# A change to a kernel

A Trainium2 kernel in raw Bass. Each change is traced through the code before it is run; then its result is given, and at the end why.

## The inputs

The reference program's inputs, by name, type and shape:

~~~text
L0_attn_x: float32 [1, 2048, 256]
L0_attn_w_aq: float32 [4, 4, 256, 128]
L0_attn_w_ak: float32 [4, 256, 128]
L0_attn_w_av: float32 [4, 256, 128]
L0_attn_w_ao: float32 [4, 4, 128, 256]
L0_ffn_w_cls: float32 [64, 256]
L0_ffn_bias: float32 [64]
L0_ffn_w_gate_up: float32 [32, 256, 256]
L0_ffn_w_down: float32 [32, 128, 256]
~~~

## The kernel

This version passes the check below. Parts that the changes do not touch are left out, as marked.

~~~python
from contextlib import ExitStack
import numpy as np
import concourse.bass as bass
from concourse import mybir
F32 = mybir.dt.float32
F32R = mybir.dt.float32r
F16 = mybir.dt.float16
BF16 = mybir.dt.bfloat16
I16 = mybir.dt.int16
U32 = mybir.dt.uint32
ALU = mybir.AluOpType
ACT = mybir.ActivationFunctionType
AX = mybir.AxisListType.X
P = 128
T, M = 2048, 256
NT = T // P
MC = M // P
E, Z, K, CAP = 32, 32, 8, 128
EZ = E + Z
FF = 128
G, H, D = 4, 4, 128
SLOT_SUB = 8
SLOT_HI = CAP // SLOT_SUB
EG = P // SLOT_HI
NG = E // EG
HALF = NT // 2
ROWS_IN, ROWS_OUT, AHEAD = 12, 8, 10
FETCH = 4
RESIDENT = 20
COMBINED = (0, 1, 2, 4)
SCATTERED = [e for e in range(E) if e not in COMBINED]
SUMS = 3
SUM_OF = [n % SUMS for n in range(len(SCATTERED))]
PAIR = 2 * P
SUM_AT = [10 + m for m in range(NT)]
ON_ACT = tuple(range(2, NT, 4))
ROW = M + E
ROWS_DRAM = T + P
EPS_LN, EPS_W, SCALE_W = 1e-5, 1e-20, 1.5
NOT_CHOSEN = 1000.0
class Steps:
    def __init__(self, eng, sem):
        self.eng, self.sem, self.n = eng, sem, 0
    def __call__(self, ins):
        ins.then_inc(self.sem, 1)
        self.n += 1
    def done(self):
        self.eng.wait_ge(self.sem, self.n)
class Signals:
    def __init__(self, nc, ctx):
        self.nc, self.ctx, self.of = nc, ctx, {}
    def __call__(self, name):
        if name not in self.of:
            self.of[name] = self.ctx.enter_context(self.nc.semaphore(f"ffn_{name}"))
        return self.of[name]
    def numbers(self):
        nums = sorted(s.num for s in self.of.values())
        assert nums == list(range(nums[0], nums[-1] + 1))
        return range(nums[0], nums[-1] + 1)
def constants(nc, ctx, x, x_in, x_loaded):
    def sb(name, shape, dt):
        return ctx.enter_context(nc.sbuf_tensor(name, shape, dt))
# ... lines 63 to 65 left out
    c["before"] = before = sb("before", [P, P], BF16)
# ... lines 67 to 77 left out
    made = ctx.enter_context(nc.semaphore("const_made"))
    with nc.Block() as block:
        @block.sync
        def _(sp):
            for q in range(4):
                ts = slice(q * NT // 4, (q + 1) * NT // 4)
                sp.dma_start(x[:, ts, :], x_in.rearrange("(t p) m -> p t m", p=P)[:, ts, :]).then_inc(x_loaded[q], 16)
        @block.gpsimd
        def _(pool):
            step = Steps(pool, made)
            step(pool.memset(ident[:, :], 0.0))
            step(pool.memset(ident16[:, :], 0.0))
            step(pool.memset(away16[:, :], 0.0))
            step(pool.memset(before[:, :], 1.0))
            step(pool.memset(future[:, :], 0.0))
            step(pool.memset(own[:, :], 1.0))
            step(pool.memset(own16[:, :], 1.0))
            step(pool.memset(same_hi[:, :], 0.0))
            step(pool.memset(ones16[:, :], 1.0))
            step(pool.memset(zeros[:, :], 0.0))
            step(pool.iota(iota_hi[:, :, :], [[SLOT_SUB, SLOT_HI], [0, NT]], base=0, channel_multiplier=0,
                           allow_small_or_imprecise_dtypes=True))
            step(pool.iota(iota_lo[:, :, :], [[1, SLOT_SUB], [0, NT]], base=0, channel_multiplier=0,
                           allow_small_or_imprecise_dtypes=True))
            step(pool.iota(token[:, :], [[P, NT]], base=1, channel_multiplier=1,
                           allow_small_or_imprecise_dtypes=True))
            step(pool.iota(spare[:, :], [[0, 1]], base=T + 1, channel_multiplier=1,
                           allow_small_or_imprecise_dtypes=True))
            step.done()
            for t, one in ((ident, 1.0), (ident16, 1.0), (away16, -NOT_CHOSEN)):
                step(pool.affine_select(out=t[:, :], in_=t[:, :], compare_op=ALU.not_equal, fill=one,
                                        base=0, pattern=[[-1, P]], channel_multiplier=1))
            step(pool.affine_select(out=before[:, :], in_=before[:, :], compare_op=ALU.is_gt, fill=0.0,
                                    base=0, pattern=[[1, P]], channel_multiplier=-1))
            step(pool.affine_select(out=future[:, :], in_=future[:, :], compare_op=ALU.is_ge, fill=-1e30,
                                    base=0, pattern=[[-1, P]], channel_multiplier=1))
            for t in (own, own16):
                step(pool.affine_select(out=t[:, :], in_=t[:, :], compare_op=ALU.is_ge, fill=0.0,
                                        base=0, pattern=[[-SLOT_HI, EG]], channel_multiplier=1))
            step.done()
            for t in (own, own16):
                step(pool.affine_select(out=t[:, :], in_=t[:, :], compare_op=ALU.is_ge, fill=0.0,
                                        base=SLOT_HI - 1, pattern=[[SLOT_HI, EG]], channel_multiplier=-1))
            for e in range(EG):
                step(pool.affine_select(out=same_hi[:, :], in_=same_hi[:, :], compare_op=ALU.not_equal, fill=1.0,
                                        base=-SLOT_HI * e, pattern=[[-1, SLOT_HI]], channel_multiplier=1))
                step.done()
    return c
def ffn(nc, n, c, sem, x, x_loaded, w, out):
    top = ExitStack()
    def sb(name, shape, dt, ctx=top):
        return ctx.enter_context(nc.sbuf_tensor(f"{n}_{name}", shape, dt))
    row_dram = nc.dram_tensor(f"{n}_row_dram", (ROWS_DRAM, ROW), F32, kind="Internal").ap()
    acc_dram = [nc.dram_tensor(f"{n}_acc_dram{a}", (ROWS_DRAM, M), F32, kind="Internal").ap() for a in range(SUMS)]
    token_rows = row_dram[0:T, :].rearrange("(t p) m -> p t m", p=P)
    token_acc = [acc_dram[a][0:T, :].rearrange("(t p) m -> p t m", p=P) for a in range(SUMS)]
    with top:
        xt_bank = [top.enter_context(nc.psum_tensor(f"{n}_xt{i}", [P, 512], F32)) for i in range(2)]
        lg = top.enter_context(nc.psum_tensor(f"{n}_lg", [P, NT, EZ], F32))
        slot_bank = [top.enter_context(nc.psum_tensor(f"{n}_slot{i}", [P, 512], F32)) for i in range(2)]
        gu_bank = [top.enter_context(nc.psum_tensor(f"{n}_gu{i}", [P, 512], F32)) for i in range(2)]
# ... lines 139 to 142 left out
        wd = sb("wd", [P, RESIDENT, M], F32)
        rows = sb("rows", [P, ROWS_IN, ROW], F32)
        rows_t = sb("rows_t", [P, 2, MC, CAP], F32)
        gate = sb("gate", [P, 2, CAP], F32)
        act_t = sb("act_t", [P, 2, CAP], F32)
        ys = sb("ys", [P, ROWS_OUT, M], F32)
        lo16 = sb("lo16", [P, E, NT], I16)
        hi16 = sb("hi16", [P, E, NT], I16)
# ... lines 151 to 156 left out
        filler = sb("filler", [P, EG], F32)
        factor = sb("factor", [P, NT], F32)
        primed = sb("primed", [P, 1], F32)
        tok = sb("tok", [P, EG], F32)
# ... lines 161 to 176 left out
        early.close()
        yc = sb("yc", [P, len(COMBINED), 2, M], F32R)
        hot = sb("hot", [P, 2, len(COMBINED), PAIR], F32R)
        acc = sb("acc", [P, SUMS, NT, M], F32)
        w_loaded, step_v, var_ready, root_done, scale_ready = map(
            sem, ("w_loaded", "step_v", "var_ready", "root_done", "scale_ready"))
        xn_act, xn_dve, xn_stored, xt_banked, xt_copied = map(
            sem, ("xn_act", "xn_dve", "xn_stored", "xt_banked", "xt_copied"))
        cls_banked, cls_copied, logits_ready, shifted, exp_done = map(
            sem, ("cls_banked", "cls_copied", "logits_ready", "shifted", "exp_done"))
        mask_ready, rank_ready, pos_read, score_ready, score_stored, factor_ready = map(
            sem, ("mask_ready", "rank_ready", "pos_read", "score_ready", "score_stored", "factor_ready"))
        group_ready, picked_ready, spread_ready, slots_banked, slots_ready = map(
            sem, ("group_ready", "picked_ready", "spread_ready", "slots_banked", "slots_ready"))
        spare_zeroed = sem("spare_zeroed")
        acc_zeroed = sem("acc_zeroed")
        exp_primed = sem("exp_primed")
        kept_warm = sem("kept_warm")
        fetched = [sem(f"fetched{i}") for i in range(E // FETCH)]
        rt_banked, rt_copied, gu_banked, silu_done, act_ready, y_banked, y_done = map(
            sem, ("rt_banked", "rt_copied", "gu_banked", "silu_done", "act_ready", "y_banked", "y_done"))
        acc_loaded = [[sem(f"acc{a}_loaded{q}") for q in range(4)] for a in range(SUMS)]
        x_added = [sem(f"x_added{a}") for a in range(SUMS)]
        iota_made, lo_done, marked, sum_banked, sum_added = map(
            sem, ("iota_made", "lo_done", "marked", "sum_banked", "sum_added"))
        stored = sem("stored")
        gathered = [top.enter_context(nc.semaphore(f"{n}_gathered{i}")) for i in range(ROWS_IN)]
        scattered = [top.enter_context(nc.semaphore(f"{n}_scattered{i}")) for i in range(SUMS)]
        def landed(n):
            return 16 * SUM_OF[:n + 1].count(SUM_OF[n])
        def combined(e):
            return sum(c <= e for c in COMBINED)
        def xn_by_act(tiles):
            return sum(t < tiles for t in ON_ACT)
        def wait_xn(eng, tiles):
            if xn_by_act(tiles):
                eng.wait_ge(xn_act, xn_by_act(tiles))
            eng.wait_ge(xn_dve, tiles - xn_by_act(tiles))
        block = top.enter_context(nc.Block())
        @block.sync
        def _(sp):
            sp.dma_start(wcls_raw[:, :], w["cls"]).then_inc(w_loaded, 16)
            sp.dma_start(bias[:, :], w["bias"].rearrange("(a n) -> a n", a=1).to_broadcast([P, EZ])).then_inc(w_loaded, 16)
            sp.dma_start(row_dram[T:T + P, :], c["zeros"][:, :]).then_inc(spare_zeroed, 16)
            def fetch(i):
                es = slice(i * FETCH, (i + 1) * FETCH)
                to = slice(i * FETCH % RESIDENT, i * FETCH % RESIDENT + FETCH)
                if i * FETCH >= RESIDENT:
                    sp.wait_ge(y_banked, (i + 1) * FETCH - RESIDENT)
                sp.dma_start(wgu[:, to].rearrange("p e c f -> p (e c) f"),
                             w["gate_up"][es].rearrange("e (c p) f -> p (e c) f", p=P)).then_inc(fetched[i], 16)
                sp.dma_start(wd[:, to], w["down"][es].rearrange("e p m -> p e m")).then_inc(fetched[i], 16)
            fetch(0)
            for a in range(SUMS):
                sp.dma_start(acc_dram[a].rearrange("(p t) m -> p t m", p=P),
                             c["zeros"][:, 0:M].unsqueeze(1).to_broadcast([P, ROWS_DRAM // P, M])).then_inc(acc_zeroed, 16)
            for q in range(4):
                ts = slice(q * NT // 4, (q + 1) * NT // 4)
                wait_xn(sp, (q + 1) * NT // 4)
                sp.dma_start(token_rows[:, ts, 0:M], xn[:, ts, :]).then_inc(xn_stored, 16)
            fetch(1)
            for h in range(2):
                hs = slice(h * HALF, (h + 1) * HALF)
                sp.wait_ge(score_ready, h + 1)
                sp.dma_start(token_rows[:, hs, M:ROW], score[:, hs, 0:E]).then_inc(score_stored, 16)
            for i in range(2, E // FETCH):
                sp.wait_ge(gu_banked, (i - 2) * FETCH + 1)
                fetch(i)
            sp.wait_ge(factor_ready, 1)
            for a in range(SUMS):
                sp.wait_ge(scattered[a], 16 * SUM_OF.count(a))
                for q in range(4):
                    ts = slice(q * NT // 4, (q + 1) * NT // 4)
                    sp.dma_start(acc[:, a, ts, :], token_acc[a][:, ts, :]).then_inc(acc_loaded[a][q], 16)
            if out is not None:
                for q in range(4):
                    ts = slice(q * NT // 4, (q + 1) * NT // 4)
                    sp.wait_ge(x_added[SUMS - 1], q + 1)
                    sp.dma_start(out.rearrange("(t p) m -> p t m", p=P)[:, ts, :], x[:, ts, :]).then_inc(stored, 16)
                sp.wait_ge(stored, 4 * 16)
        @block.gpsimd
        def _(pool):
            def gather(e):
                if e >= ROWS_IN:
                    pool.wait_ge(y_done, e - ROWS_IN + 1)
                    if e - ROWS_IN in COMBINED:
                        pool.wait_ge(lo_done, combined(e - ROWS_IN))
                if e % EG == 0:
                    pool.wait_ge(slots_ready, e // EG + 1)
                pool.indirect_dma_start(
                    out=rows[:, e % ROWS_IN, :], out_offset=None, in_=row_dram,
                    in_offset=bass.IndirectOffsetOnAxis(tok_index[:, e:e + 1], 0)).then_inc(gathered[e % ROWS_IN], 16)
            def scatter(n):
                e, a = SCATTERED[n], SUM_OF[n]
                pool.wait_ge(y_done, e + 1)
                if a in SUM_OF[:n]:
                    pool.wait_ge(scattered[a], landed(n) - 16)
                pool.indirect_dma_start(
                    out=acc_dram[a], out_offset=bass.IndirectOffsetOnAxis(tok_index[:, e:e + 1], 0),
                    in_=ys[:, n % ROWS_OUT, :], in_offset=None, compute_op=ALU.add).then_inc(scattered[a], 16)
            pool.iota(iota_t[:, :], [[1, T]], base=0, channel_multiplier=0,
                      allow_small_or_imprecise_dtypes=True).then_inc(iota_made, 1)
            pool.wait_ge(spare_zeroed, 16)
            pool.wait_ge(xn_stored, 64)
            pool.wait_ge(score_stored, 32)
            for e in range(AHEAD):
                gather(e)
            pool.wait_ge(acc_zeroed, 16 * SUMS)
            for e in range(E):
                if e + AHEAD < E:
                    gather(e + AHEAD)
                if e in SCATTERED:
                    scatter(SCATTERED.index(e))
        @block.scalar
        def _(act):
            def normalize(t):
                nc.scalar.activation(xn[:, t, :], x[:, t, :], ACT.Identity, bias=small[:, 8, t:t + 1],
                                     scale=small[:, 2, t:t + 1]).then_inc(xn_act, 1)
            def evict(q):
                act.wait_ge(xt_banked, q + 1)
                nc.scalar.activation(
                    xn_t[:, :, q * 2 * P:(q + 1) * 2 * P].rearrange("p c (t j) -> p t c j", t=2),
                    xt_bank[q % 2][:, :].rearrange("p (t c j) -> p t c j", t=2, c=MC), ACT.Copy).then_inc(xt_copied, 1)
            def exponent(h):
                hs = slice(h * HALF, (h + 1) * HALF)
                act.wait_ge(shifted, h + 1)
                nc.scalar.activation(score[:, hs, :], biased[:, hs, :], ACT.Exp).then_inc(exp_done, 1)
            act.wait_ge(var_ready, 1)
            nc.scalar.activation(small[:, 1, :], small[:, 0, :], ACT.Sqrt).then_inc(root_done, 1)
            nc.scalar.activation(primed[:, :], c["spare"][:, :], ACT.Exp, scale=0.0).then_inc(exp_primed, 1)
            act.wait_ge(cls_banked, 1)
            nc.scalar.activation(wcls_t[:, :, :], lg[:, 0:MC, :], ACT.Copy).then_inc(cls_copied, 1)
            act.wait_ge(scale_ready, 1)
            normalize(ON_ACT[0])
            normalize(ON_ACT[1])
            for q in range(NT // 2):
                evict(q)
                if q < 2:
                    normalize(ON_ACT[q + 2])
                if q == 5:
                    exponent(0)
            exponent(1)
            def silu(e):
                act.wait_ge(gu_banked, e + 1)
                if e >= 2:
                    act.wait_ge(act_ready, e - 1)
                nc.scalar.activation(gate[:, e % 2, :], gu_bank[e % 2][:, 0:CAP], ACT.Silu).then_inc(silu_done, 1)
            def weigh(e):
                act.wait_ge(y_banked, e + 1)
                weight = rows[:, e % ROWS_IN, M + e:M + e + 1]
                if e in COMBINED:
                    nc.scalar.activation(yc[:, COMBINED.index(e), 0, :], y_bank[e % 2], ACT.Copy, scale=weight).then_inc(y_done, 1)
                else:
                    n = SCATTERED.index(e)
                    if n >= ROWS_OUT:
                        act.wait_ge(scattered[SUM_OF[n - ROWS_OUT]], landed(n - ROWS_OUT))
                    nc.scalar.activation(ys[:, n % ROWS_OUT, :], y_bank[e % 2], ACT.Copy, scale=weight).then_inc(y_done, 1)
            for e in range(E + 1):
                if e < E:
                    silu(e)
                if e > 0:
                    weigh(e - 1)
        @block.tensor
        def _(pe):
            def keep_warm(n):
                for _ in range(n):
                    ins = pe.matmul(gu_bank[0][:, :], c["ident16"][:, :],
                                    c["ones16"][:, :].unsqueeze(1).to_broadcast([P, 512 // P, P]), start=True, stop=True)
                ins.then_inc(kept_warm, 1)
            keep_warm(30 if x_loaded is not None else 42)
            pe.wait_ge(w_loaded, 32)
            for ch in range(MC):
                ins = pe.transpose(lg[:, ch, :], wcls_raw[:, ch * P:(ch + 1) * P], c["ident"][0:EZ, 0:EZ])
            ins.then_inc(cls_banked, 1)
            def logits(q):
                pe.wait_ge(xt_copied, q + 1)
                for t in range(2 * q, 2 * q + 2):
                    for ch in range(MC):
                        ins = pe.matmul(lg[:, t, :], xn_t[:, ch, t * P:(t + 1) * P], wcls_t[:, ch, :],
                                        start=ch == 0, stop=ch == MC - 1)
                if q % (HALF // 2) == HALF // 2 - 1:
                    ins.then_inc(logits_ready, 1)
# ... lines 359 to 372 left out
            for h in range(2):
                ts = slice(h * HALF, (h + 1) * HALF)
                keep_warm((12, 26)[h])
                pe.wait_ge(mask_ready, h + 1)
                pe.matmul(rank[:, ts, :], c["before"][:, :], mask16[:, ts, 0:E], start=h == 0, stop=False,
                          skip_group_check=True)
                ins = pe.matmul(rank[:, ts, :], c["away16"][:, :], mask16[:, ts, 0:E], start=False, stop=False,
                                skip_group_check=True)
                for t in range(h * HALF, min((h + 1) * HALF, NT - 1)):
# ... lines 382 to 385 left out
            def pick(g):
                pe.wait_ge(group_ready, g + 1)
                if g == 1:
                    pe.wait_ge(pos_read, 1)
                if g >= 2:
                    pe.wait_ge(slots_ready, g - 1)
                for t in range(NT):
                    ins = pe.matmul(slot_bank[(g + 1) % 2][:, 0:EG * SLOT_SUB],
                                    hot_hi[:, g % 2, :, :, t].rearrange("p e a -> p (e a)"),
                                    vals[:, g % 2, :, :, t].rearrange("p e b -> p (e b)"),
                                    start=t == 0, stop=t == NT - 1)
                ins.then_inc(picked_ready, 1)
            def place(g):
                pe.wait_ge(spread_ready, g + 1)
                pe.matmul(slot_bank[(g + 1) % 2][:, 256:256 + EG], spread[:, :, :].rearrange("p a b -> p (a b)"),
                          c["own16"][:, :], start=True, stop=True).then_inc(slots_banked, 1)
            def turn(e):
                pe.wait_ge(gathered[e % ROWS_IN], 16 * (e // ROWS_IN + 1))
                if e >= 2:
                    pe.wait_ge(rt_copied, e - 1)
                for ch in range(MC):
                    ins = pe.transpose(xt_bank[e % 2][:, ch * P:(ch + 1) * P], rows[:, e % ROWS_IN, ch * P:(ch + 1) * P],
                                       c["ident"][:, :])
                ins.then_inc(rt_banked, 1)
            def gate_up(e):
                if e % FETCH == 0:
                    pe.wait_ge(fetched[e // FETCH], 32)
                pe.wait_ge(rt_copied, e + 1)
                if e >= 2:
                    pe.wait_ge(act_ready, e - 1)
                for half in range(2):
                    for ch in range(MC):
                        ins = pe.matmul(gu_bank[e % 2][:, half * CAP:(half + 1) * CAP],
                                        wgu[:, e % RESIDENT, ch, half * FF:(half + 1) * FF], rows_t[:, e % 2, ch, :],
                                        start=ch == 0, stop=ch == MC - 1)
                ins.then_inc(gu_banked, 1)
            def down(e):
                pe.wait_ge(act_ready, e + 1)
                if e >= 2:
                    pe.wait_ge(y_done, e - 1)
                    if e - 2 in COMBINED:
                        pe.wait_ge(lo_done, combined(e - 2))
                pe.matmul(y_bank[e % 2], act_t[:, e % 2, :], wd[:, e % RESIDENT, :], start=True, stop=True).then_inc(y_banked, 1)
            def sum_tile(m):
                if m == 0:
                    pe.wait_ge(slots_ready, NG)
                    pe.wait_ge(y_done, COMBINED[-1] + 1)
                    pe.wait_ge(lo_done, len(COMBINED))
                pe.wait_ge(marked, m // 2 + 1)
                if m >= 2:
# ... lines 436 to 463 left out
        def _(dve):
# ... lines 465 to 475 left out
            v.done()
            dve.tensor_scalar(var, mv[:, :, 1], EPS_LN, None, ALU.add).then_inc(var_ready, 1)
            dve.wait_ge(root_done, 1)
            v(dve.reciprocal(inv, root))
# ... lines 480 to 487 left out
            v.done()
            dve.scalar_tensor_tensor(small[:, 8, :], mv[:, :, 0], -1.0, inv, ALU.mult, ALU.mult).then_inc(scale_ready, 1)
            for t in range(NT):
                if t not in ON_ACT:
                    dve.tensor_scalar(xn[:, t, :], x[:, t, :], mv[:, t, 0:1], inv[:, t:t + 1],
                                      ALU.subtract, ALU.mult).then_inc(xn_dve, 1)
            big, den, chosen, zero_w = (small[:, i, :] for i in range(4, 8))
            def over(a, width):
                return a.unsqueeze(2).to_broadcast([P, a.shape[1], width])
            def choose(h):
# ... lines 498 to 506 left out
                v.done()
                dve.tensor_tensor(score[:, hs, :], score[:, hs, :], over(den[:, hs], EZ), ALU.mult).then_inc(score_ready, 1)
                dve.wait_ge(score_ready, h + 1)
                v(dve.tensor_tensor(biased[:, hs, :], score[:, hs, :],
# ... lines 511 to 522 left out
            def weight_factor():
# ... lines 524 to 529 left out
                v.done()
                v(dve.tensor_scalar(chosen, chosen, EPS_W, None, ALU.add))
                v.done()
                v(dve.reciprocal(chosen, chosen))
                v.done()
                v(dve.tensor_scalar(chosen, chosen, SCALE_W, None, ALU.mult))
                v.done()
                v(dve.tensor_tensor(zero_w, zero_w, chosen, ALU.mult))
                v.done()
                v(dve.scalar_tensor_tensor(zero_w, zero_w, 1.0, chosen, ALU.add, ALU.mult))
                v.done()
                dve.tensor_scalar(factor[:, :], zero_w, 0.5, None, ALU.mult).then_inc(factor_ready, 1)
            dve.wait_ge(rank_ready, 1)
            dve.tensor_scalar(pos16[:, :, :], rank.rearrange("p t e -> p e t"), NOT_CHOSEN, None, ALU.add).then_inc(pos_read, 1)
            dve.wait_ge(pos_read, 1)
            v(dve.tensor_scalar(lo16[:, :, :], pos16[:, :, :], SLOT_SUB - 1, None, ALU.bitwise_and))
            v.done()
            v(dve.tensor_tensor(hi16[:, :, :], pos16[:, :, :], lo16[:, :, :], ALU.subtract))
            v.done()
            def mark_hi(g):
                es = slice(g * EG, (g + 1) * EG)
                if g >= 2:
                    dve.wait_ge(picked_ready, g - 1)
                v(dve.tensor_tensor(hot_hi[:, g % 2],
                                    hi16[:, es, :].unsqueeze(2).to_broadcast([P, EG, SLOT_HI, NT]),
                                    c["iota_hi"][:, :, :].unsqueeze(1).to_broadcast([P, EG, SLOT_HI, NT]), ALU.is_equal))
            def mark_lo(g):
                es = slice(g * EG, (g + 1) * EG)
                v(dve.tensor_tensor(hot_lo[:, :, :, :],
                                    lo16[:, es, :].unsqueeze(2).to_broadcast([P, EG, SLOT_SUB, NT]),
                                    c["iota_lo"][:, :, :].unsqueeze(1).to_broadcast([P, EG, SLOT_SUB, NT]), ALU.is_equal))
                v.done()
                dve.tensor_tensor(vals[:, g % 2], hot_lo[:, :, :, :],
                                  c["token"][:, :].unsqueeze(1).unsqueeze(1).to_broadcast([P, EG, SLOT_SUB, NT]),
                                  ALU.mult).then_inc(group_ready, 1)
                dve.wait_ge(group_ready, g + 1)
            def spread_out(g):
                dve.wait_ge(picked_ready, g + 1)
                v(dve.tensor_tensor(picked[:, :, :], slot_bank[(g + 1) % 2][:, 0:EG * SLOT_SUB].rearrange("p (e b) -> p b e", e=EG),
                                    c["own"][:, :].unsqueeze(1).to_broadcast([P, SLOT_SUB, EG]), ALU.mult))
                v.done()
                v(dve.tensor_reduce(summed[:, :], picked[:, :, :], AX, ALU.add))
                v.done()
                dve.tensor_tensor(spread[:, :, :], summed[:, :].unsqueeze(1).to_broadcast([P, SLOT_HI, SLOT_SUB]),
                                  c["same_hi"][:, :].unsqueeze(2).to_broadcast([P, SLOT_HI, SLOT_SUB]),
                                  ALU.mult).then_inc(spread_ready, 1)
            def index(g):
                dve.wait_ge(slots_banked, g + 1)
                got = slot_bank[(g + 1) % 2][:, 256:256 + EG]
                v(dve.tensor_scalar(filler[:, :], got, 0.0, c["spare"][:, :], ALU.is_equal, ALU.mult))
                v.done()
                if g == 0:
                    v(dve.tensor_scalar(tok[:, :], got, -1.0, None, ALU.add))
                dve.scalar_tensor_tensor(tok_index[:, g * EG:(g + 1) * EG], got, -1.0, filler[:, :],
                                         ALU.add, ALU.add).then_inc(slots_ready, 1)
            dve.wait_ge(iota_made, 1)
            mark_hi(0)
            mark_lo(0)
            mark_hi(1)
            spread_out(0)
            index(0)
            mark_lo(1)
            spread_out(1)
            index(1)
            def copy_rows(e):
                dve.wait_ge(rt_banked, e + 1)
                if e >= 2:
                    dve.wait_ge(gu_banked, e - 1)
                dve.tensor_copy(rows_t[:, e % 2], xt_bank[e % 2][:, 0:M].rearrange("p (c s) -> p c s", c=MC)).then_inc(rt_copied, 1)
            def gated(e):
                dve.wait_ge(silu_done, e + 1)
                if e >= 2:
                    dve.wait_ge(y_banked, e - 1)
                dve.tensor_tensor(act_t[:, e % 2, :], gate[:, e % 2, :], gu_bank[e % 2][:, CAP:2 * CAP],
                                  ALU.mult).then_inc(act_ready, 1)
            def lower(e):
                k = COMBINED.index(e)
                dve.wait_ge(y_done, e + 1)
                dve.scalar_tensor_tensor(yc[:, k, 1, :], y_bank[e % 2], rows[:, e % ROWS_IN, M + e:M + e + 1],
                                         yc[:, k, 0, :].bitcast(F32), ALU.mult, ALU.subtract).then_inc(lo_done, 1)
            def mark_tokens(p, ks):
                if ks[0] == 0 and p >= 2:
                    dve.wait_ge(sum_banked, 2 * (p - 1))
                for k in ks:
                    ins = dve.tensor_scalar(hot[:, p % 2, k, :], iota_t[:, p * PAIR:(p + 1) * PAIR],
                                            tok[:, COMBINED[k]:COMBINED[k] + 1], None, ALU.is_equal)
                if ks[-1] == len(COMBINED) - 1:
                    ins.then_inc(marked, 1)
            def add_sum(m):
                dve.wait_ge(sum_banked, m + 1)
                dve.scalar_tensor_tensor(x[:, m, :], slot_bank[m % 2][:, 0:M], factor[:, m:m + 1], x[:, m, :],
                                         ALU.mult, ALU.add).then_inc(sum_added, 1)
            copy_rows(0)
            for e in range(E):
                if e + 1 < E:
                    copy_rows(e + 1)
                gated(e)
                if e - 1 in COMBINED:
                    lower(e - 1)
                if e == FACTOR_AT:
                    weight_factor()
                for m in range(NT):
                    if m % 2 == 0 and e == SUM_AT[m] - 2:
                        mark_tokens(m // 2, range(0, 2))
                    if m % 2 == 0 and e == SUM_AT[m] - 1:
                        mark_tokens(m // 2, range(2, 4))
                    if e == SUM_AT[m] + 1:
                        add_sum(m)
                for g in range(2, NG):
                    if e == PICK_AT[g] - 2:
                        mark_hi(g)
                    if e == PICK_AT[g] - 1:
                        mark_lo(g)
                    if e == PLACE_AT[g] - 1:
                        spread_out(g)
                    if e == PLACE_AT[g]:
                        index(g)
            dve.wait_ge(factor_ready, 1)
            for a in range(SUMS):
                for q in range(4):
                    dve.wait_ge(acc_loaded[a][q], 16)
                    for t in range(q * NT // 4, (q + 1) * NT // 4):
                        ins = dve.scalar_tensor_tensor(x[:, t, :], acc[:, a, t, :], factor[:, t:t + 1], x[:, t, :],
                                                       ALU.mult, ALU.add)
                    ins.then_inc(x_added[a], 1)
                if a + 1 < SUMS:
                    dve.wait_ge(x_added[a], 4)
PICK_AT = {2: 2, 3: 6}
PLACE_AT = {2: 4, 3: 8}
FACTOR_AT = 9
NB = 4
BW = NB * P
BLOCKS = T // BW
CHUNKS = NB * BLOCKS * (BLOCKS + 1) // 2
ITEMS = CHUNKS
ADDS = 2 * BLOCKS
SLOTS = 3
ROWS = NB * BLOCKS
STATS = 8
def chunk_cols(a, ch):
    i, edges = a // NB, [c * BW for c in range(a // NB + 1)] + [(a + 1) * P]
    if a % NB == 0 and i:
        edges[i] -= P
    return edges[ch], edges[ch + 1]
def chunk_no(a, ch):
    return sum(r // NB + 1 for r in range(a)) + ch
def item_no(i, j):
    return NB * i * (i + 1) // 2 + j
PE_ORDER = {
# ... lines 679 to 696 left out
DVE_ORDER = {
# ... lines 698 to 711 left out
ACT_ORDER = {
# ... lines 713 to 726 left out
POOL_ORDER = {
# ... lines 728 to 733 left out
def steps_of(text):
    plan = []
    for word in text.split():
        nxt = int(word.endswith("+"))
        word = word.rstrip("+")
        if word[0] == "W":
            plan.append(("W" + word[1], (), nxt) if word[1] in "OQ" else ("WKV", (word[1],), nxt))
        elif word[0] in "XY" and word[1] != "V":
            plan.append((word[0], (word[1], int(word[2:])), nxt))
# ... lines 743 to 746 left out
def bank_uses(plan):
    return [s[:2] for s in plan if s[0] in ("T", "R")]
def attention(nc, c, ffn_signals, x, w, cos_dram, sin_dram):
    top = ExitStack()
    def sb(name, shape, dt, ctx=top):
        return ctx.enter_context(nc.sbuf_tensor(f"at_{name}", shape, dt))
    def sem(name):
        return top.enter_context(nc.semaphore(f"at_{name}"))
# ... lines 755 to 757 left out
    with top:
        s_bank = [top.enter_context(nc.psum_tensor(f"at_s{i}", [P, BW], F32)) for i in range(BLOCKS)]
        t_bank = [top.enter_context(nc.psum_tensor(f"at_t{i}", [P, BW], F32)) for i in range(SLOTS)]
        o_bank = top.enter_context(nc.psum_tensor("at_o", [P, BW], F32))
# ... lines 762 to 805 left out
        XG = BLOCKS * (1 + H)
        def walk(eng, order, steps):
            body, tails = steps_of(order["body"]), {kind: steps_of(order[kind]) for kind in ("next", "edge", "last")}
            steps(steps_of(order["open"]), "open", 0, 0, 0)
            with eng.Fori(0, G - 1) as g:
                with eng.Fori(0, H - 1) as h:
                    steps(body + tails["next"], "next", g * H + h, g, h)
                steps(body + tails["edge"], "edge", g * H + H - 1, g, H - 1)
            with eng.Fori(0, H - 1) as h:
                steps(body + tails["next"], "next", (G - 1) * H + h, G - 1, h)
            steps(body + tails["last"], "last", G * H - 1, G - 1, H - 1)
# ... lines 817 to 820 left out
        def score_bank(a, ch):
            return s_bank[chunk_no(a, ch) % BLOCKS]
        def bank_of(kind, step):
            return uses[kind].index(step) % SLOTS
        def wait_bank(eng, kind, step, hh):
            n = uses[kind].index(step) - SLOTS
            before, back = (uses[kind][n], 0) if n >= 0 else (last[n], 1)
            if before[0] == "T":
                eng.wait_ge(t_lo, (hh - back) * ITEMS + item_no(*before[1]) + 2)
            else:
                eng.wait_ge(r_added, (hh - back) * ADDS + 2 * before[1][0] + before[1][1] + 3)
        def chunk_at(kind, what, ch, g, h, nxt):
            if kind == "open":
                return 2 * ch + (what == "Q")
            if kind == "edge" and nxt:
                g, h = g + 1, 0
            elif nxt:
                h = h + 1
            return g * XG + ch if what == "K" else g * XG + BLOCKS + h * BLOCKS + ch
        spare_bank = t_bank + [o_bank]
        first_bank = s_bank + spare_bank
        def turn_slot(kind, which):
            return chunk_at(kind, which[0], which[1], 0, 0, 0) % 2
        def x_bank(kind, which):
            return first_bank[chunk_at(kind, which[0], which[1], 0, 0, 0)] if kind == "open" else s_bank[which[1]]
        def v_bank(kind, ch):
            return spare_bank[ch] if kind == "open" else s_bank[ch]
        def v_turned(kind):
            return vt_open if kind == "open" else vt
        block = top.enter_context(nc.Block())
        @block.sync
        def _(sp):
            def load_kv(which, g):
                sp.dma_start(wkv_raw[:, :, :], w[which][g].rearrange("(c p) d -> p c d", p=P)).then_inc(wkv_loaded, 16)
            def load_q(hh):
                sp.dma_start(wq_raw[:, :, :], w["q"].rearrange("g h (c p) d -> (g h) p c d", p=P)[hh]).then_inc(wq_loaded, 16)
            def load_o(hh):
                sp.dma_start(wo_raw[:, :], w["o"].rearrange("g h d m -> (g h) d m")[hh]).then_inc(wo_loaded, 16)
            load_kv("k", 0)
            load_q(0)
            sp.dma_start(wv_raw, w["v"][0].rearrange("(c p) d -> p c d", p=P)).then_inc(wv_loaded, 16)
            for ch in range(BLOCKS):
                cs = slice(ch * BW, (ch + 1) * BW)
                sp.dma_start(cos[:, cs], cos_dram[:, cs]).then_inc(tables_loaded[ch], 16)
                sp.dma_start(sin[:, cs], sin_dram[:, cs]).then_inc(tables_loaded[ch], 16)
            load_o(0)
            sp.sem_clear(ffn_signals)
            def load_next(hh):
                sp.wait_ge(wq_split, hh + 1)
                load_q(hh + 1)
                sp.wait_ge(wo_split, hh + 1)
                load_o(hh + 1)
            with sp.Fori(0, G - 1) as g:
                with sp.Fori(0, H) as h:
                    load_next(g * H + h)
                sp.wait_ge(wkv_split, 2 * g + 2)
                load_kv("k", g + 1)
                sp.wait_ge(wkv_split, 2 * g + 3)
                load_kv("v", g + 1)
            with sp.Fori(0, H - 1) as h:
                load_next((G - 1) * H + h)
        @block.gpsimd
        def _(pool):
            def split(parts, raw, done, count):
                pool.tensor_copy(parts[:, 0], raw).then_inc(split_hi, 1)
                pool.wait_ge(split_hi, count)
                pool.tensor_tensor(parts[:, 1], raw, parts[:, 0].bitcast(F32), ALU.subtract).then_inc(done, 1)
            def steps(plan, kind, hh, g, h):
                for what, which, nxt in plan:
                    if what == "WKV":
                        if which[0] == "V":
                            pool.wait_ge(wv_loaded, 16)
                            split(wv_open, wv_raw, wkv_split, 3)
                        else:
                            pool.wait_ge(wkv_loaded, 16)
                            split(wkv, wkv_raw[:, :, :], wkv_split, 1)
                    elif what == "WQ":
                        pool.wait_ge(wq_loaded, 16)
                        split(wq, wq_raw[:, :, :], wq_split, 2)
                    elif what == "X":
                        n = chunk_at(kind, which[0], which[1], g, h, nxt)
                        r = turn_slot(kind, which)
                        cs = slice(which[1] * BW, (which[1] + 1) * BW)
                        if kind == "open" and which[0] == "K":
                            pool.wait_ge(tables_loaded[which[1]], 32)
                        pool.wait_ge(x_swapped, 2 * (n + 1))
                        pool.tensor_tensor(swapped[:, r, :], swapped[:, r, :], sin[:, cs], ALU.mult).then_inc(x_sin, 1)
                        pool.wait_ge(x_sin, n + 1)
                        pool.wait_ge(x_cos, n + 1)
                        pool.tensor_tensor(turned[:, r, :], turned[:, r, :], swapped[:, r, :], ALU.add).then_inc(x_turned, 1)
            walk(pool, POOL_ORDER, steps)
        @block.scalar
        def _(act):
            act.wait_ge(var_ready, 1)
            nc.scalar.activation(small[:, 1, :], small[:, 0, :], ACT.Sqrt).then_inc(root_done, 1)
            nc.scalar.activation(primed[:, :], c["spare"][:, :], ACT.Exp, scale=0.0).then_inc(exp_primed, 1)
            act.wait_ge(scale_ready, 1)
            def steps(plan, kind, hh, g, h):
                for what, which, nxt in plan:
                    if what == "C":
                        t, = which
                        nc.scalar.activation(xn[:, t, :], x[:, t, :], ACT.Identity, bias=small[:, 4, t:t + 1],
                                             scale=small[:, 2, t:t + 1]).then_inc(xn_act, 1)
                    elif what == "D":
                        q, = which
                        act.wait_ge(xt_banked, q + 1)
                        nc.scalar.activation(xt[:, 0, :, q * 2 * P:(q + 1) * 2 * P].rearrange("p c (t j) -> p t c j", t=2),
                                             first_bank[q][:, :].rearrange("p (t c j) -> p t c j", t=2, c=MC),
                                             ACT.Copy).then_inc(xt_hi, 1)
                    elif what == "X":
                        n = chunk_at(kind, which[0], which[1], g, h, nxt)
                        r = turn_slot(kind, which)
                        act.wait_ge(x_banked, n + 1)
                        act.wait_ge(x_hi, n + 1)
                        for half in range(2):
                            nc.scalar.activation(swapped[half * 64:half * 64 + 64, r, :],
                                                 x_bank(kind, which)[64 - half * 64:128 - half * 64, :],
                                                 ACT.Copy).then_inc(x_swapped, 1)
                    elif what == "Y":
                        n = chunk_at(kind, which[0], which[1], g, h, nxt)
                        dst = kt if which[0] == "K" else qt
                        act.wait_ge(x_turned, n + 1)
                        nc.scalar.activation(dst[:, 0, which[1] * BW:(which[1] + 1) * BW], turned[:, turn_slot(kind, which), :],
                                             ACT.Copy).then_inc(x_hi, 1)
                    elif what == "U":
                        ch, = which
                        act.wait_ge(u_banked, (g + nxt) * BLOCKS + ch + 1)
                        nc.scalar.activation(v_turned(kind)[:, ch * BW:(ch + 1) * BW], v_bank(kind, ch)[:, :], ACT.Copy).then_inc(u_copied, 1)
                    elif what == "XV":
                        ch, = which
                        gg = g + nxt
                        act.wait_ge(v_banked, gg * BLOCKS + ch + 1)
                        nc.scalar.activation(vv[:, 0, ch * NB:(ch + 1) * NB, :],
                                             v_bank(kind, ch)[:, :].rearrange("p (t d) -> p t d", t=NB), ACT.Copy).then_inc(v_hi, 1)
                    elif what == "E":
                        a, ch = which
                        k0, k1 = chunk_cols(a, ch)
                        act.wait_ge(max_ready, (hh + nxt) * ROWS + a + 1)
                        nc.scalar.activation(prob[(a // NB) % 2][:, a % NB, k0:k1],
                                             score_bank(a, ch)[:, 0:k1 - k0], ACT.Exp, bias=neg_max[:, a % STATS:a % STATS + 1],
                                             accum_out=row_sum[:, a % STATS, ch:ch + 1]).then_inc(exp_done, 1)
                    elif what == "T":
                        i, j = which
                        c0 = max(j - NB * i, 0) * P
                        act.wait_ge(t_banked, hh * ITEMS + item_no(i, j) + 1)
                        nc.scalar.activation(pt[:, item_no(i, j) % SLOTS, 0, c0:], t_bank[bank_of(kind, (what, which))][:, c0:],
                                             ACT.Copy).then_inc(t_hi, 1)
                    elif what == "O":
                        act.wait_ge(pv_done, hh * ITEMS + item_no(which[0], NB * (which[0] + 1) - 1) + 1)
                        nc.scalar.activation(ot[:, 0, :], o_bank[:, :], ACT.Copy).then_inc(o_hi, 1)
            walk(act, ACT_ORDER, steps)
        @block.tensor
        def _(pe):
# ... lines 974 to 977 left out
            PAIRS = ((0, 0), (0, 1), (1, 0))
# ... lines 979 to 1095 left out
        def _(dve):
# ... lines 1097 to 1109 left out
            var, root, inv, tmp = (small[:, i, :] for i in range(4))
            dve.tensor_scalar(var, mv[:, :, 1], EPS_LN, None, ALU.add).then_inc(var_ready, 1)
            dve.wait_ge(root_done, 1)
            v(dve.reciprocal(inv, root))
# ... lines 1114 to 1121 left out
            v.done()
            dve.scalar_tensor_tensor(small[:, 4, :], mv[:, :, 0], -1.0, inv, ALU.mult, ALU.mult).then_inc(scale_ready, 1)
            def split(parts, raw, done, count):
                dve.tensor_copy(parts[:, 0], raw).then_inc(split_hi, 1)
                dve.wait_ge(split_hi, count)
                dve.tensor_tensor(parts[:, 1], raw, parts[:, 0].bitcast(F32), ALU.subtract).then_inc(done, 1)
            def steps(plan, kind, hh, g, h):
                for what, which, nxt in plan:
                    if what == "C":
                        t, = which
                        dve.tensor_scalar(xn[:, t, :], x[:, t, :], mv[:, t, 0:1], inv[:, t:t + 1],
                                          ALU.subtract, ALU.mult).then_inc(xn_dve, 1)
                    elif what == "D":
                        q, = which
# ... lines 1136 to 1163 left out
                    elif what == "X":
# ... lines 1165 to 1170 left out
                        dve.wait_ge(x_swapped, 2 * (n + 1))
                        dve.tensor_tensor(turned[:, r, :], x_bank(kind, which)[:, :], cos[:, cs], ALU.mult).then_inc(x_cos, 1)
                    elif what == "Y":
                        n = chunk_at(kind, which[0], which[1], g, h, nxt)
# ... lines 1175 to 1184 left out
                    elif what == "S":
# ... lines 1186 to 1192 left out
                        ins = dve.tensor_reduce(out, score_bank(a, ch)[:, 0:width], AX, ALU.max, negate=n == 1)
                        ins.then_inc(max_part if n > 1 else max_ready, 1)
                        if n > 1 and ch == n - 1:
                            dve.wait_ge(max_part, (hh + nxt) * (CHUNKS - NB) + chunk_no(a, 0) - NB + n)
                            dve.tensor_reduce(neg_max[:, st:st + 1], row_max[:, st, 0:n], AX, ALU.max, negate=True)\
                               .then_inc(max_ready, 1)
                    elif what == "N":
# ... lines 1200 to 1204 left out
                        if n > 1:
                            dve.tensor_reduce(block_sum[:, :], row_sum[:, at, 0:n], AX, ALU.add).then_inc(sum_part, 1)
                            dve.wait_ge(sum_part, (hh + nxt) * (BLOCKS - 1) + i)
                        dve.reciprocal(inv_sum[:, NB * i:NB * i + NB],
                                       block_sum[:, :] if n > 1 else row_sum[:, at, 0]).then_inc(inv_ready, 1)
                    elif what == "T":
                        i, j = which
# ... lines 1212 to 1231 left out
def program(nc, x_in, w_aq, w_ak, w_av, w_ao, w_cls, bias, w_gate_up, w_down, cos, sin, out):
    with ExitStack() as ctx:
        x = ctx.enter_context(nc.sbuf_tensor("x", [P, NT, M], F32))
        x_loaded = [ctx.enter_context(nc.semaphore(f"x_loaded{q}")) for q in range(4)]
        c = constants(nc, ctx, x, x_in[0], x_loaded)
        wf = {"cls": w_cls, "bias": bias, "gate_up": w_gate_up, "down": w_down}
        wa = {"q": w_aq, "k": w_ak, "v": w_av, "o": w_ao}
        signals = Signals(nc, ctx)
        ffn(nc, "ffn1", c, signals, x, x_loaded, wf, None)
        attention(nc, c, signals.numbers(), x, wa, cos, sin)
        ffn(nc, "ffn2", c, signals, x, None, wf, out[0])
_INS = ["L0_attn_x", "L0_attn_w_aq", "L0_attn_w_ak", "L0_attn_w_av", "L0_attn_w_ao",
        "L0_ffn_w_cls", "L0_ffn_bias", "L0_ffn_w_gate_up", "L0_ffn_w_down"]
_OUTS = [((1, T, M), "float32")]
def rotation_tables():
    half = D // 2
    freqs = np.power(np.float32(10000.0), -np.arange(half, dtype=np.float32) / np.float32(half)).astype(np.float32)
    angles = (np.arange(T, dtype=np.float32)[:, None] * freqs[None, :]).astype(np.float64)
    scale = D ** -0.25
    cos, sin = np.cos(angles).T * scale, np.sin(angles).T * scale
    return (np.ascontiguousarray(np.concatenate([cos, cos]).astype(np.float32)),
            np.ascontiguousarray(np.concatenate([-sin, sin]).astype(np.float32)))
def kernel(**inputs):
# ... lines 1255 to 1262 left out
    for name, a in laid.items():
        a = _np.ascontiguousarray(a)
        arrays[f"in_{name}_dram"] = a
        args.append(nc.dram_tensor(f"in_{name}_dram", a.shape, _mybir.dt.from_np(a.dtype), kind="ExternalInput").ap())
    for i, (shape, dtype) in enumerate(_OUTS):
        dt = _mybir.dt.from_np(_np.dtype(dtype))
        args.append(nc.dram_tensor(f"out_{i}_dram", shape, dt, kind="ExternalOutput").ap())
# ... lines 1270 to 1273 left out
~~~

## The check

Each version is built for the chip and then run in the instruction-level simulator with its race detector on. The run must end, and the outputs must be finite and agree with the reference within bounds. A version can fail by a data race, a semaphore race, a deadlock, NaN or inf, wrong values, a read of memory that it has not written, or a refusal by the build. The simulator fills memory that was never written with NaN and refuses most reads of bytes that still belong to an earlier tile.

## Change 1, to the kernel above

~~~diff
--- before.py
+++ after.py
@@ -24,13 +24,16 @@
 EG = P // SLOT_HI
 NG = E // EG
 HALF = NT // 2
-ROWS_IN, ROWS_OUT, AHEAD = 12, 8, 10
+ROWS_IN, ROWS_OUT = 12, 8
 FETCH = 4
 RESIDENT = 20
 COMBINED = (0, 1, 2, 4)
 SCATTERED = [e for e in range(E) if e not in COMBINED]
 SUMS = 3
-SUM_OF = [n % SUMS for n in range(len(SCATTERED))]
+EARLY_END = 15
+SUM_OF = [n % SUMS if n < EARLY_END else 1 + n % 2 for n in range(len(SCATTERED))]
+EARLY_ADD = [24 + q for q in range(NT // 2)]
+GATHERED_AT = [min(E, ROWS_IN + 2 + (4 * n + 2) // 5) for n in range(len(SCATTERED))]
 PAIR = 2 * P
 SUM_AT = [10 + m for m in range(NT)]
 ON_ACT = tuple(range(2, NT, 4))
@@ -195,7 +198,8 @@
         fetched = [sem(f"fetched{i}") for i in range(E // FETCH)]
         rt_banked, rt_copied, gu_banked, silu_done, act_ready, y_banked, y_done = map(
             sem, ("rt_banked", "rt_copied", "gu_banked", "silu_done", "act_ready", "y_banked", "y_done"))
-        acc_loaded = [[sem(f"acc{a}_loaded{q}") for q in range(4)] for a in range(SUMS)]
+        early_loaded = [sem(f"early_loaded{q}") for q in range(NT // 2)]
+        acc_loaded = [None] + [[sem(f"acc{a}_loaded{q}") for q in range(4)] for a in range(1, SUMS)]
         x_added = [sem(f"x_added{a}") for a in range(SUMS)]
         iota_made, lo_done, marked, sum_banked, sum_added = map(
             sem, ("iota_made", "lo_done", "marked", "sum_banked", "sum_added"))
@@ -243,7 +247,12 @@
                 sp.wait_ge(gu_banked, (i - 2) * FETCH + 1)
                 fetch(i)
             sp.wait_ge(factor_ready, 1)
-            for a in range(SUMS):
+            sp.wait_ge(scattered[0], 16 * SUM_OF.count(0))
+            for q in range(NT // 2):
+                ts = slice(2 * q, 2 * q + 2)
+                sp.wait_ge(gu_banked, EARLY_ADD[q] - 2)
+                sp.dma_start(acc[:, 0, ts, :], token_acc[0][:, ts, :]).then_inc(early_loaded[q], 16)
+            for a in range(1, SUMS):
                 sp.wait_ge(scattered[a], 16 * SUM_OF.count(a))
                 for q in range(4):
                     ts = slice(q * NT // 4, (q + 1) * NT // 4)
@@ -279,14 +288,13 @@
             pool.wait_ge(spare_zeroed, 16)
             pool.wait_ge(xn_stored, 64)
             pool.wait_ge(score_stored, 32)
-            for e in range(AHEAD):
+            for e in range(GATHERED_AT[0]):
                 gather(e)
             pool.wait_ge(acc_zeroed, 16 * SUMS)
-            for e in range(E):
-                if e + AHEAD < E:
-                    gather(e + AHEAD)
-                if e in SCATTERED:
-                    scatter(SCATTERED.index(e))
+            for n in range(len(SCATTERED)):
+                if n and GATHERED_AT[n] > GATHERED_AT[n - 1]:
+                    gather(GATHERED_AT[n] - 1)
+                scatter(n)
         @block.scalar
         def _(act):
             def normalize(t):
@@ -619,11 +627,19 @@
                 dve.wait_ge(sum_banked, m + 1)
                 dve.scalar_tensor_tensor(x[:, m, :], slot_bank[m % 2][:, 0:M], factor[:, m:m + 1], x[:, m, :],
                                          ALU.mult, ALU.add).then_inc(sum_added, 1)
+            def add_early(q):
+                dve.wait_ge(early_loaded[q], 16)
+                for t in range(2 * q, 2 * q + 2):
+                    ins = dve.scalar_tensor_tensor(x[:, t, :], acc[:, 0, t, :], factor[:, t:t + 1], x[:, t, :],
+                                                   ALU.mult, ALU.add)
+                ins.then_inc(x_added[0], 1)
             copy_rows(0)
             for e in range(E):
                 if e + 1 < E:
                     copy_rows(e + 1)
                 gated(e)
+                if e in EARLY_ADD:
+                    add_early(EARLY_ADD.index(e))
                 if e - 1 in COMBINED:
                     lower(e - 1)
                 if e == FACTOR_AT:
@@ -644,8 +660,8 @@
                         spread_out(g)
                     if e == PLACE_AT[g]:
                         index(g)
-            dve.wait_ge(factor_ready, 1)
-            for a in range(SUMS):
+            dve.wait_ge(x_added[0], NT // 2)
+            for a in range(1, SUMS):
                 for q in range(4):
                     dve.wait_ge(acc_loaded[a][q], 16)
                     for t in range(q * NT // 4, (q + 1) * NT // 4):
~~~

### Trace

1. The hunks, in order.
   - Constants: `AHEAD` goes. `EARLY_END`, `EARLY_ADD` and `GATHERED_AT` arrive, and `SUM_OF` gets a new map.
   - Semaphores: eight `early_loaded`, and `acc_loaded[0]` becomes None.
   - sync: `acc[:, 0]` is loaded in eight pieces of two tiles, each after a `gu_banked` wait. Sums 1 and 2 load as before.
   - gpsimd: 14 gathers come first, then one gather at most before each scatter.
   - vector: `add_early(q)` writes `x` tiles 2q and 2q+1 at e = 24+q.
   - Tail: it waits `x_added[0]` for 8, and its loop starts at a = 1. The wait on `factor_ready` goes.

2. The maps. `SCATTERED` is 3, 5, 6, ..., 31, 28 entries, so expert = n+4 for n ≥ 1. For n = 0..14 each sum gets 5. For n = 15..27, `1 + n % 2` gives 2, 1, 2, ..., 2, which is seven for sum 2 and six for sum 1. The counts are 5, 11 and 12, total 28. Sum 0 takes n = 0, 3, 6, 9, 12, which are experts 3, 7, 10, 13, 16. No later n maps to 0, so 16*5 = 80 is the final value of `scattered[0]`.

3. Is every row gathered exactly once? `GATHERED_AT` = min(32, 14 + (4n+2)//5): 14, 15, 16, 16, 17, 18, 19, 20, 20, 21, ..., n=20: 30, n=21: 31, n=22: 32, then 32. The step is 0 or 1. The first loop issues 0..13, n=1 issues `gather(14)`, n=4 issues `gather(16)`, and n=22 issues `gather(31)`. Each occurs once and in order.

4. Do the first 14 gathers block anything? `rows` has 12 slots. `gather(12)` reuses slot 0, waiting `y_done` ≥ 1 and `lo_done` ≥ 1. `gather(13)` waits for 2 and 2. `y_done` 1 needs expert 0's gather, matmuls and `weigh(0)`. `lower(0)` runs at DVE e=1 and `lower(1)` at e=2. None of these waits on a scatter, since `act.wait_ge(scattered...)` starts at n = 8. `gather(8)` waits `slots_ready` 2, set before the DVE expert loop. They all advance without Pool.

5. Are the later gathers issued in time? `gather(16)` needs `slots_ready` 3 (DVE e=4), `y_done` 5 and `lo_done` 4 (`lower(4)` at e=5). `gather(24)` comes at n=14 and needs `slots_ready` 4 (e=8). Before the gather at n stands scatter n-1, which waits `y_done` n+4. The tightest case is `gather(31)` at n=22, behind `y_done` 26, which needs `down(25)`. Could PE sit in `turn(31)` before `down(25)`? `turn(31)` also waits `rt_copied` 30, so `copy_rows(29)` at DVE e=28, which follows `gated(27)` and its wait for `y_banked` 26. PE must already have run `down(25)`, so the gather cannot be starved by that order.

6. Reuse of rows. Readers of slot e%12 are `turn(e)`, `weigh(e)` and, for combined experts, `lower(e)`. `gather(e+12)` waits `y_done` e+1, which follows the first two, and for 0, 1, 2, 4 also `lo_done` 1, 2, 3, 4. `gathered[0]` goes from 16 to 32 only after `turn(0)` has passed its wait. Issue distance plays no part in these guards.

7. Scatter chains. `landed(15)` = 16*6 = 96 on `scattered[2]`, so scatter 15 waits 80, which is scatter 14 landed. `landed(16)` = 96 on `scattered[1]`, and it waits 80, from n=13. One DMA per semaphore is in flight, as the Trainium skill's page on DMA asks for when it warns about two DMAs sharing a semaphore. `weigh` for n=23 waits `scattered[2]` ≥ 96 before reusing `ys[7]`. That is scatter 15, which needs only `y_done` 20, so no cycle closes.

8. Early loads. After `fetch(7)` (its waits are `gu_banked` 21 and `y_banked` 12), sync waits `factor_ready`, `scattered[0]` 80, then `gu_banked` 22, 23, ..., 29. All fetches are issued earlier, so PE is not starved of weights. `scattered[0]` 80 needs scatter n=12 with `y_done` 17 and Pool work before it, including `gather(23)` with `y_done` 12. DVE meets `early_loaded[0]` at e=24 after `gated(24)`, where `gu_banked` is at least 25. At e=31, `early_loaded[7]` needs only 29. No load depends on a DVE step behind its own wait.

9. DRAM ordering. The loads read `acc_dram[0]` rows 0..2047 while scatters into `acc_dram[1]` and `[2]` continue. These are separate tensors. All five additions into sum 0 landed by 80, and `acc_zeroed` precedes the first.

10. SBUF bytes of `acc`. It is allocated after `early.close()`, and its sum 0 is now written near e=22 rather than at the end. Could an early tenant still be live? The early allocations are left out. On the printed lines, routing work ends by e=9: `index(3)` at 8, `weight_factor` at 9, and sync waits `factor_ready`. The PE users precede `gu_banked` 22 in its order, with `xn` and `score` stored before any gather. `iota_t` is read up to e=23 by `mark_tokens(7)`; its allocation line is not printed, so no overlap can be claimed. The buffers `yc`, `hot` and `acc` are disjoint, and `acc` does not grow.

11. Same-engine hazards on `x`. `add_sum(m)` runs at e = 11+m, `add_early` for tile t at 24 + t//2. At e=24 they touch tiles 0, 1 and 13; at e=25, 2, 3 and 14; at e=26, 4, 5 and 15. The closest pair is tile 15: written at e=26, read at e=31. The Trainium skill's Vector page says a DRAIN alone does not make a read-after-write safe. Here `gated(31)` waits `y_banked` 30, `down(29)` waits `act_ready` 30, which is `gated(29)`, a DVE instruction behind that write on a strict FIFO queue. Tile 13 (e=24 to e=30) has `y_banked` 29 and `act_ready` 29 between. Both close with iterations to spare.

12. `factor` and the tail. `factor` is written at e=9. `early_loaded` follows sync's `factor_ready` wait, so the removed DVE wait is covered transitively. Each `add_early` increments `x_added[0]` once, total 8 = `NT // 2`. The tail waits 8 before sum 1, then `x_added[1]` 4 before sum 2. The output store still watches `x_added[2]`. All 16 tiles get each sum exactly once.

13. Names and semaphores. `acc_loaded[0]` is indexed nowhere in the printed lines, nor is `AHEAD`. The net is four more semaphores, made through `sem` before `gathered`, so `numbers()` stays contiguous. They are cleared in `attention` after the ffn1 block and reused in ffn2. Operands of `add_early` have the form of the tail's own: fp32 SBUF tensors with a [P, 1] scalar.

14. Weighing. No fault is met in the printed lines. The riskiest new access is the DMA into `acc[:, 0]` during the expert loop, closed by `sp.wait_ge(factor_ready, 1)` and `sp.wait_ge(gu_banked, EARLY_ADD[q] - 2)`, with the unseen `early` tenants as the remainder. A data race there would be the likeliest failure. The forecast is a pass.

Verdict before the run: it passes the check (chance of passing: 87 in 100).

### Result

The version passed the check. It also gave the right result on a Trainium2 chip.

## Why change 1 passed

A near version deadlocked:

~~~text
DeadlockException: Deadlock detected!
simulate(): machine quiescent with 5 timeline(s) still parked — deadlock:
  Core 0: PL waits for ACT, ACT waits for PE, PE waits for PL.
  The program has branches, so an instruction said to be still to come may never run.
  Core 0: PL is stuck at I-446 (EventSemaphore, just before kernel.py:283): ffn_y_done (Sem149) is 27 and must be >= 28. ACT I-670 (Activation, kernel.py:341) would add 1, but comes 1 instruction after I-669, where ACT is stuck; 36 more instructions would add to it.
[cut]
~~~

From that version to this one:

~~~diff
--- before.py
+++ after.py
@@ -34,5 +34,5 @@
 SUM_OF = [n % SUMS if n < EARLY_END else 1 + n % 2 for n in range(len(SCATTERED))]
 EARLY_ADD = [24 + q for q in range(NT // 2)]
-GATHERED_AT = [ROWS_IN + 2 + (n * 2 + 1) // 3 for n in range(len(SCATTERED))]
+GATHERED_AT = [min(E, ROWS_IN + 2 + (4 * n + 2) // 5) for n in range(len(SCATTERED))]
 PAIR = 2 * P
 SUM_AT = [10 + m for m in range(NT)]
@@ -293,5 +293,5 @@
             pool.wait_ge(acc_zeroed, 16 * SUMS)
             for n in range(len(SCATTERED)):
-                if n and GATHERED_AT[n] > GATHERED_AT[n - 1] and GATHERED_AT[n] <= E:
+                if n and GATHERED_AT[n] > GATHERED_AT[n - 1]:
                     gather(GATHERED_AT[n] - 1)
                 scatter(n)
~~~

Moving gathers between scatters makes Pool's program order a deadlock risk. `scatter(n)` first blocks on `pool.wait_ge(y_done, e + 1)`, so every gather needed to reach that count must already be issued.

The near message shows it. Pool needs `ffn_y_done` 28 and has 27; the wait stands in `scatter(23)`, expert 27. With `(n * 2 + 1) // 3`, `GATHERED_AT[23]` is 29: gathers 0..28 are issued, and `gather(29)` waits until n = 24, behind this scatter. ACT's next increment is `weigh(27)`, one instruction behind its wait for `y_banked` 28, which waits for PE. PE waits for Pool, likely in `turn(29)`, whose order before `down(27)` is left out but fits the message.

On that reading, `scatter(n)` needs `GATHERED_AT[n]` of at least min(E, n+7) for n ≥ 1. The near formula meets this through n = 22 (29 against 29) and first misses at n = 23 (29 against 30). `min(E, ROWS_IN + 2 + (4 * n + 2) // 5)` gives 31 at n = 21 and 32 from n = 22, so all gathers are issued before `scatter(22)`. The gathers' own guards are earlier: `gather(31)` needs only `y_done` 20. The rule comes from the code and the message. The early additions are guarded separately by `factor_ready`, `scattered[0]` and `early_loaded`.

The trace in hindsight. The forecast was right. Step 5 looked in the right place, at `gather(31)` behind `y_done` 26, but its proof is false: `turn(31)` waits on `gathered` before it waits for `rt_copied` 30, so the later wait does not show that `down(25)` has run. It also did not name `silu(26)` standing before `weigh(25)`. What rules the cycle out is PE's order, which is left out; on the reading above, `scatter(21)` needs 28 gathers and has 31.
Step 5, "which waits `y_done` n+4": at n = 1 scatter 0 waits 4, not 5.
Step 7, "which needs only `y_done` 20": scatter 15 also waits `scattered[2]` 80.
Step 14, "The riskiest new access is the DMA into `acc[:, 0]`": the near run shows the gather schedule was the fragile place.
Step 10 rested on the left-out `early` allocations and PE order; the pass settles that doubt for the simulator's race check, and the chip run gave the right result.

To carry over. When gathers and scatters share one in-order queue and their interleaving changes, check for every scatter that the gathers issued before its `y_done` wait cover what the other engines must consume to reach that count, including their look-ahead.
